# A change to a kernel

A Trainium2 kernel in Tile for eight cores. Each change is traced through the code before it is run; then its result is given, and at the end why.

## The inputs

From the reference program:

~~~python
kernel_name = 'mk_flamingo_gated_d1_seqx_r4_5f0d0f'
~~~

The reference program's inputs, by name, type and shape, before any split over the cores:

~~~text
x: bfloat16 [32, 112, 256]
ctx_1024: bfloat16 [32, 375, 256]
fside_Bx16_0: bfloat16 [32, 16]
g_xattn: bfloat16 [1]
g_ffn: bfloat16 [1]
L0_xattn_ln1_w: bfloat16 [256]
L0_xattn_ln1_b: bfloat16 [256]
L0_xattn_ln2_w: bfloat16 [256]
L0_xattn_ln2_b: bfloat16 [256]
L0_xattn_Wq: bfloat16 [256, 1024]
L0_xattn_Wkv: bfloat16 [256, 2048]
L0_xattn_Wout: bfloat16 [1024, 256]
L0_ffn_w1: bfloat16 [1024, 256]
L0_ffn_b1: bfloat16 [1024]
L0_ffn_w2: bfloat16 [256, 1024]
L0_ffn_b2: bfloat16 [256]
~~~

## The kernel

This version passes the check below.

~~~python
import concourse.bass as bass
import concourse.tile as tile
from concourse import mybir
from concourse.masks import make_identity
CORES = ("core_a", "core_b", "hbm")
BF = mybir.dt.bfloat16
F16 = mybir.dt.float16
F32 = mybir.dt.float32
AF = mybir.ActivationFunctionType
OP = mybir.AluOpType
AX = mybir.AxisListType
NB = 4
S = 112
L = 375
D = 256
H = 16
DH = 64
F = 1024
EPS = 1e-5
MAGIC = 1536.0
GPAD = 8 * S + 16
NWARM = 15
def input_shard_spec():
    return {
        "x": (CORES, None, None),
        "ctx_1024": (CORES, None, None),
        "fside_Bx16_0": (CORES, None),
        "L0_ffn_w1": (CORES, None),
        "L0_ffn_w2": (None, CORES),
    }
def kernel(tc: tile.TileContext, ins: dict, outs: list) -> None:
    nc = tc.nc
    x, ctx, fs = ins["x"], ins["ctx_1024"], ins["fside_Bx16_0"]
    Wq, Wkv, Wout = ins["L0_xattn_Wq"], ins["L0_xattn_Wkv"], ins["L0_xattn_Wout"]
    w1, w2 = ins["L0_ffn_w1"], ins["L0_ffn_w2"]
    out = outs[0]
    V, A, G, PE = nc.vector, nc.scalar, nc.gpsimd, nc.tensor
    with (
        tc.tile_pool(name="cst", bufs=1) as cst,
        tc.tile_pool(name="wk", bufs=2) as wk,
        tc.tile_pool(name="sm", bufs=4) as sm,
        tc.tile_pool(name="pq", bufs=2, space=bass.MemoryType.PSUM) as pq,
        tc.tile_pool(name="pg", bufs=4, space=bass.MemoryType.PSUM) as pg,
    ):
        cx = cst.tile([128, 12, D], BF, name="cx")
        cflat = ctx[:, :, :].rearrange("b l d -> (b l) d")
        xs = cst.tile([S, NB, D], BF, name="xs")
        wkv = cst.tile([128, 2, 2 * H * DH], BF, name="wkv")
        wq = cst.tile([128, 2, H * DH], BF, name="wq")
        w1l = cst.tile([128, D], BF, name="w1l")
        w2l = cst.tile([128, 2, 128], BF, name="w2l")
        wo = cst.tile([128, 8, D], BF, name="wo")
        prm = cst.tile([4, 128], BF, name="prm")
        prm2 = cst.tile([4, 128], BF, name="prm2")
        fsb = cst.tile([128, NB, H], BF, name="fsb")
        gts = cst.tile([128, 2], BF, name="gts")
        b1z = cst.tile([128, F], BF, name="b1z")
        G.memset(b1z[:], 0.0)
        b2b = cst.tile([128, D], BF, name="b2b")
        def load_ctx(g):
            hi = min(3, (1500 - g * 384) // 128)
            nc.sync.dma_start(
                out=cx[:, 3 * g:3 * g + hi, :],
                in_=cflat[g * 384:g * 384 + hi * 128, :].rearrange("(t p) d -> p t d", p=128),
            )
        def load_prm(i):
            nm = ["L0_xattn_ln1_w", "L0_xattn_ln1_b", "L0_xattn_ln2_w", "L0_xattn_ln2_b"][i]
            nc.sync.dma_start(out=(prm, prm2)[i // 2][2 * (i % 2):2 * (i % 2) + 2, :], in_=ins[nm][:].rearrange("(k p) -> k p", p=128))
        load_ctx(0)
        nc.scalar.dma_start(out=wkv[:, :, 0:1024], in_=Wkv[:, 0:1024].rearrange("(k p) n -> p k n", p=128))
        nc.sync.dma_start(out=xs[:], in_=x[:, :, :].rearrange("b s d -> s b d"))
        nc.scalar.dma_start(out=wq[:], in_=Wq[:, :].rearrange("(k p) n -> p k n", p=128))
        for i in range(4):
            load_prm(i)
        nc.sync.dma_start(out=fsb[:].rearrange("p b h -> p (b h)"), in_=fs[:, :].rearrange("b h -> (b h)").partition_broadcast(128))
        nc.scalar.dma_start(out=wkv[:, :, 1024:2048], in_=Wkv[:, 1024:2048].rearrange("(k p) n -> p k n", p=128))
        load_ctx(1)
        nc.sync.dma_start(out=gts[:, 0:1], in_=ins["g_xattn"][:].partition_broadcast(128))
        nc.sync.dma_start(out=gts[:, 1:2], in_=ins["g_ffn"][:].partition_broadcast(128))
        load_ctx(2)
        load_ctx(3)
        nc.sync.dma_start(out=cx[0:92, 11, :], in_=cflat[1408:1500, :])
        nc.sync.dma_start(out=wo[:], in_=Wout[:, :].rearrange("(k p) n -> p k n", p=128))
        nc.sync.dma_start(out=w1l[:], in_=w1[:, :])
        nc.sync.dma_start(out=w2l[:], in_=w2[:, :].rearrange("(k p) n -> p k n", p=128))
        nc.sync.dma_start(out=b1z[0:2, :], in_=ins["L0_ffn_b1"][:].partition_broadcast(2))
        nc.sync.dma_start(out=b2b[:], in_=ins["L0_ffn_b2"][:].partition_broadcast(128))
        pre = cst.tile([128, 1], F32, name="pre")
        V.memset(pre[:], 0.0)
        A.activation(pre[:], pre[:], AF.Exp)
        idb = cst.tile([128, 128], BF, name="idb")
        warm = cst.tile([128, 512], BF, name="warm")
        V.memset(warm[:], 0.0)
        wps2 = pq.tile([128, 2, 512], F32, name="wps", tag="qk")
        wps = wps2[:, 0, :]
        for i in range(NWARM):
            PE.matmul(wps, warm[:, 0:128], warm[:], start=True, stop=True)
        make_identity(nc, idb[:])
        mgc = cst.tile([128, 1], F32, name="mgc")
        V.memset(mgc[:], MAGIC)
        idh = cst.tile([128, 128], F16, name="idh")
        G.tensor_copy(idh[:], idb[:])
        ones = cst.tile([128, 128], F32, name="ones")
        V.memset(ones[:], 1.0)
        mhalf = cst.tile([128, 8], F32, name="mhalf")
        V.memset(mhalf[:], -0.5)
        pT = [[cst.tile([128, 3, GPAD], BF, name=f"pT{i}{g}") for g in range(2)] for i in range(NB)]
        vt = [cst.tile([128, 3, H, DH + 1], BF, name=f"vt{b}") for b in range(NB)]
        tg = cst.tile([128, 2], F32, name="tg")
        znT = cst.tile([128, 2, 1536], BF, name="znT")
        V.memset(znT[:, :, 1500:1536], 0.0)
        def rpow(dst, src, n):
            G.tensor_tensor(out=dst, in0=src, in1=mhalf[0:src.shape[0], 0:n], op=OP.pow)
        mvc = cst.tile([128, 12, 2], F32, name="mvc")
        rc = cst.tile([128, 12], F32, name="rc")
        zc = cx
        def ctx_stats(g):
            for t in range(3 * g, 3 * g + 3):
                n = 92 if t == 11 else 128
                st = sm.tile([128, 6], F32, name="stc")
                V.bn_stats(st[0:n, :], cx[0:n, t, :])
                V.bn_aggr(mvc[0:n, t, :], st[0:n, :])
            parts = [(3 * g, 3, 128)] if g < 3 else [(9, 2, 128), (11, 1, 92)]
            for (t0, nt, n) in parts:
                vv = sm.tile([128, 3], F32, name="vv")
                if g <= 1:
                    V.tensor_scalar(vv[0:n, 0:nt], mvc[0:n, t0:t0 + nt, 1], EPS, None, op0=OP.add)
                else:
                    G.tensor_scalar(vv[0:n, 0:nt], mvc[0:n, t0:t0 + nt, 1], 1.0, EPS, op0=OP.mult, op1=OP.add)
                rpow(rc[0:n, t0:t0 + nt], vv[0:n, 0:nt], nt)
            yield
            for (t0, nt, n) in parts:
                if g > 1:
                    nm = sm.tile([128, 3], F32, name="nm")
                    G.tensor_scalar(nm[0:n, 0:nt], mvc[0:n, t0:t0 + nt, 0], -1.0, 0.0, op0=OP.mult, op1=OP.add)
                    G.tensor_tensor(out=nm[0:n, 0:nt], in0=nm[0:n, 0:nt], in1=rc[0:n, t0:t0 + nt], op=OP.mult)
                for t in range(t0, t0 + nt):
                    if g <= 1:
                        V.tensor_scalar(zc[0:n, t, :], cx[0:n, t, :], mvc[0:n, t, 0:1], rc[0:n, t:t + 1], op0=OP.subtract, op1=OP.mult)
                    else:
                        G.tensor_scalar(zc[0:n, t, :], cx[0:n, t, :], rc[0:n, t:t + 1], nm[0:n, t - t0:t - t0 + 1], op0=OP.mult, op1=OP.add)
        def ctx_T(g):
            for k in range(2):
                tp = pg.tile([128, 384], BF, name="tp", tag="g")
                w = 0
                for j in range(3):
                    t = 3 * g + j
                    n = 92 if t == 11 else 128
                    PE.transpose(tp[:, w:w + n], zc[0:n, t, k * 128:(k + 1) * 128], idb[0:n, 0:n])
                    w += n
                if g == 0 and k == 1:
                    A.activation(znT[:, k, 0:w], tp[:, 0:w], AF.Identity, scale=prc[:, k:k + 1], bias=prc[:, 2 + k:3 + k])
                else:
                    V.tensor_scalar(znT[:, k, g * 384:g * 384 + w], tp[:, 0:w], prc[:, k:k + 1], prc[:, 2 + k:3 + k], op0=OP.mult, op1=OP.add)
                yield
        prc = cst.tile([128, 8], F32, name="prc")
        def params(i):
            pp = wps2[:, 1, 8 * i:8 * i + 2].bitcast(BF)
            PE.transpose(pp, (prm, prm2)[i][:], idb[0:4, 0:4])
            V.tensor_copy(prc[:, 4 * i:4 * i + 4], pp)
        mvx = cst.tile([S, NB, 2], F32, name="mvx")
        zx = cst.tile([S, NB, D], BF, name="zx")
        zxT = cst.tile([128, 2, NB * S], BF, name="zxT")
        def xln():
            st6 = sm.tile([S, NB, 6], F32, name="st6")
            for b in range(2):
                V.bn_stats(st6[:, b, :], xs[:, b, :])
            yield
            for b in range(2, NB):
                V.bn_stats(st6[:, b, :], xs[:, b, :])
            for b in range(NB):
                V.bn_aggr(mvx[:, b, :], st6[:, b, :])
            ve = sm.tile([S, NB], F32, name="ve")
            V.tensor_scalar(ve[:], mvx[:, :, 1], 1.0 + EPS, EPS * EPS, op0=OP.mult, op1=OP.add)
            r2 = sm.tile([S, NB], F32, name="r2")
            rpow(r2[:], ve[:], NB)
            yield
            for b in range(NB):
                V.tensor_scalar(zx[:, b, :], xs[:, b, :], mvx[:, b, 0:1], r2[:, b:b + 1], op0=OP.subtract, op1=OP.mult)
                if b % 2:
                    yield
        qsh = cst.tile([128, 8, NB], F32, name="qsh")
        qsc = cst.tile([128, 8, NB], F32, name="qsc")
        def qparams():
            for half in range(2):
                sl = slice(half * 64, half * 64 + 64)
                V.tensor_copy(qsh[sl, :, :], fsb[sl, :, half::2].rearrange("p b t -> p t b"))
            V.tensor_scalar(qsc[:], qsh[:], 1.0, None, op0=OP.add)
        qT = cst.tile([128, 8, NB * S], BF, name="qT")
        qf = [cst.tile([128, 8, S], F32, name=f"qf{i}") for i in range(1)]
        def xT():
            for k in range(2):
                tp = pg.tile([128, NB * S], BF, name="tp", tag="g")
                for b in range(NB):
                    PE.transpose(tp[:, b * S:(b + 1) * S], zx[:, b, k * 128:(k + 1) * 128], idb[0:S, 0:S])
                V.tensor_scalar(zxT[:, k, :], tp[:], prc[:, 4 + k:5 + k], prc[:, 6 + k:7 + k], op0=OP.mult, op1=OP.add)
                yield
        def qproj(b):
            bank = [pg.tile([128, 512], F32, name="psq", tag="g")[:] for _ in range(2)]
            for m in range(8):
                for k in range(2):
                    PE.matmul(bank[m // 4][:, (m % 4) * S:(m % 4 + 1) * S], wq[:, k, m * 128:(m + 1) * 128],
                              zxT[:, k, b * S:(b + 1) * S], start=(k == 0), stop=(k == 1))
            if b == 0:
                for m in range(8):
                    qo, pi = qT[:, m, b * S:(b + 1) * S], bank[m // 4][:, (m % 4) * S:(m % 4 + 1) * S]
                    if m >= 4:
                        V.tensor_scalar(qo, pi, qsc[:, m, b:b + 1], qsh[:, m, b:b + 1], op0=OP.mult, op1=OP.add)
                    else:
                        A.activation(qo, pi, AF.Identity, scale=qsc[:, m, b:b + 1], bias=qsh[:, m, b:b + 1])
            else:
                f = qf[0]
                for a in range(2):
                    V.tensor_tensor(out=f[:, 4 * a:4 * a + 4, :], in0=bank[a][:, 0:4 * S].rearrange("p (m q) -> p m q", q=S),
                                    in1=qsc[:, 4 * a:4 * a + 4, b:b + 1].to_broadcast([128, 4, S]), op=OP.mult)
                G.tensor_tensor(out=qT[:, :, b * S:(b + 1) * S], in0=f[:], in1=qsh[:, :, b:b + 1].to_broadcast([128, 8, S]), op=OP.add)
            yield
        kT = [cst.tile([128, 8, 378], BF, name=f"kT{b}") for b in range(3)]
        kT.append(kT[0])
        def kproj(b):
            for m in range(8):
                ps = pg.tile([128, 378], F32, name="psk", tag="g")
                for k in range(2):
                    PE.matmul(ps[:], wkv[:, k, m * 128:(m + 1) * 128], znT[:, k, b * L:b * L + 378], start=(k == 0), stop=(k == 1))
                if m % 4 if b else m % 2:
                    V.tensor_copy(kT[b][:, m, :], ps[:])
                else:
                    A.copy(kT[b][:, m, :], ps[:])
                yield
        def vproj(b):
            for t in range(3):
                for n in range(2):
                    ps = pg.tile([128, 512], F32, name="psv", tag="g")
                    for k in range(2):
                        PE.matmul(ps[:], znT[:, k, b * L + 125 * t:b * L + 125 * t + 128],
                                  wkv[:, k, 1024 + n * 512:1024 + (n + 1) * 512], start=(k == 0), stop=(k == 1))
                    src = ps[:].rearrange("p (h d) -> p h d", d=DH)
                    if (2 * t + n not in (0, 1)) if b == 0 else 2 * t + n != 4:
                        A.copy(vt[b][:, t, 8 * n:8 * n + 8, 0:DH], src)
                    else:
                        V.tensor_copy(vt[b][:, t, 8 * n:8 * n + 8, 0:DH], src)
                    yield
        x1 = cst.tile([S, NB, D], F32, name="x1")
        last_exp = []
        def qk_exp(b):
            P = pT[b]
            for g in range(2):
                for t in range(3):
                    qk = pq.tile([128, 2, 512], F32, name="qk", tag="qk")
                    for j in range(4):
                        m = 4 * g + j
                        for par in range(2):
                            sl = slice(par * 64, par * 64 + 64)
                            PE.matmul(qk[:, par, j * S:(j + 1) * S], kT[b][sl, m, 125 * t:125 * t + 128],
                                      qT[sl, m, b * S:(b + 1) * S], start=True, stop=True)
                    e = A.activation(
                        P[g][0:125, t, 0:8 * S].rearrange("p (j r q) -> p r j q", r=2, q=S),
                        qk[0:125, :, 0:4 * S].rearrange("p r (j q) -> p r j q", q=S),
                        AF.Exp, scale=0.125)
                    last_exp[:] = [e]
                    yield
        rsall = cst.tile([S, NB, H], F32, name="rsall")
        def project(b, at):
            tp = pg.tile([128, 8 * S], BF, name="tpa", tag="g")
            for m in range(8):
                PE.transpose(tp[:, m * S:(m + 1) * S], at[:, 2 * m:2 * m + 2, :].rearrange("p h d -> p (h d)"), idb[0:S, 0:S])
            aT = wk.tile([128, 8 * S], BF, name="aT")
            V.tensor_copy(aT[:], tp[:])
            yield
            po = pg.tile([S, D], F32, name="po", tag="g")
            for m in range(8):
                PE.matmul(po[:], aT[:, m * S:(m + 1) * S], wo[:, m, :], start=(m == 0), stop=(m == 7))
            V.scalar_tensor_tensor(out=x1[:, b, :], in0=po[:], scalar=tg[0:S, 0:1], in1=xs[:, b, :], op0=OP.mult, op1=OP.add)
            yield
        def av_out(b):
            P = pT[b]
            at = wk.tile([S, H, DH], BF, name="at")
            for h0, nh in ((0, 6), (6, 5), (11, 5)):
                av = pg.tile([128, 6, DH + 1], F32, name="av", tag="g")
                for i in range(nh):
                    h = h0 + i
                    for t in range(3):
                        PE.matmul(av[:, i, :], P[h // 8][0:125, t, (h % 8) * S:(h % 8) * S + 128],
                                  vt[b][0:125, t, h, :], start=(t == 0), stop=(t == 2))
                rs = rsall[:, b, h0:h0 + nh].unsqueeze(2)
                V.reciprocal(rs, av[0:S, 0:nh, DH:DH + 1])
                V.tensor_tensor(out=at[:, h0:h0 + nh, :], in0=av[0:S, 0:nh, 0:DH],
                                in1=rs.to_broadcast([S, nh, DH]), op=OP.mult)
                yield
            yield from project(b, at)
        wall = cst.tile([128, 8, 512], BF, name="wall")
        wsall = cst.tile([128, 8, 2], F32, name="wsall")
        ws = cst.tile([128, 2], F32, name="ws")
        wloc = cst.tile([128, 512], BF, name="wloc")
        wdq = cst.tile([128, 2], F32, name="wdq")
        wsc = cst.tile([128, 2], F32, name="wsc")
        wcf = cst.tile([128, 3], F32, name="wcf")
        junk = cst.tile([128, F], BF, name="junk")
        def wabs():
            A.activation(junk[:, 0:D], w1l[:], AF.Abs, accum_out=ws[:, 0:1])
            A.activation(junk[:, 0:D], w2l[:].rearrange("p k f -> p (k f)"), AF.Abs, accum_out=ws[:, 1:2])
            gather(wsall[:], ws[:], 4)
            yield
        def wquant():
            red = sm.tile([128, 2], F32, name="red")
            V.tensor_reduce(red[:], wsall[:].rearrange("p r i -> p i r"), axis=AX.X, op=OP.add)
            pt = pg.tile([128, 2], F32, name="pt", tag="g")
            PE.matmul(pt[:], ones[:], red[:], start=True, stop=True)
            V.tensor_scalar(wdq[:], pt[:], 1.0 / (D * F), 1e-5, op0=OP.mult, op1=OP.max)
            V.reciprocal(wsc[:], wdq[:])
            yield
            wh = cst.tile([128, 512], F16, name="wh")
            V.tensor_scalar(wh[:, 0:D], w1l[:], wsc[:, 0:1], MAGIC, op0=OP.mult, op1=OP.add)
            V.tensor_scalar(wh[:, D:2 * D], w2l[:].rearrange("p k f -> p (k f)"), wsc[:, 1:2], MAGIC, op0=OP.mult, op1=OP.add)
            V.tensor_scalar(wh[:], wh[:], MAGIC - 1.0, MAGIC + 1.0, op0=OP.max, op1=OP.min)
            yield
            tp = pg.tile([128, 512], F16, name="tpw", tag="g")
            for k in range(4):
                PE.transpose(tp[:, k * 128:(k + 1) * 128], wh[:, k * 128:(k + 1) * 128], idh[:])
            V.tensor_scalar(wloc[:], tp[:], MAGIC, None, op0=OP.subtract)
            gather(wall[:], wloc[:], 5)
            V.tensor_copy(wcf[:, 0:1], wsc[:, 0:1])
            V.tensor_copy(wcf[:, 1:2], wdq[:, 0:1])
            V.tensor_tensor(out=wcf[:, 2:3], in0=wdq[:, 1:2], in1=tg[:, 1:2], op=OP.mult)
            yield
        oloc = [cst.tile([S, D], BF, name=f"oloc{b}") for b in range(NB)]
        tb2 = cst.tile([128, D], F32, name="tb2")
        icT = [cst.tile([128, S], BF, name=f"icT{i}") for i in range(2)]
        for i in range(2):
            G.memset(icT[i][:], 0.0)
        def ffn(b):
            st = sm.tile([S, 6], F32, name="fst")
            mv = sm.tile([S, 2], F32, name="fmv")
            V.bn_stats(st[:], x1[:, b, :])
            V.bn_aggr(mv[:], st[:])
            c = sm.tile([S, 10], F32, name="fc")
            G.tensor_scalar(c[:, 0:1], mv[:, 1:2], 1.0 + EPS, EPS * EPS, op0=OP.mult, op1=OP.add)
            rpow(c[:, 1:2], c[:, 0:1], 1)
            G.tensor_tensor(out=c[:, 2:3], in0=c[:, 0:1], in1=c[:, 1:2], op=OP.mult)
            G.tensor_tensor(out=c[:, 3:4], in0=c[:, 2:3], in1=wcf[0:S, 0:1], op=OP.mult)
            G.tensor_tensor(out=c[:, 8:9], in0=c[:, 1:2], in1=wcf[0:S, 1:2], op=OP.mult)
            xc = wk.tile([S, D], F32, name="xc")
            V.tensor_scalar(xc[:], x1[:, b, :], mv[:, 0:1], None, op0=OP.subtract)
            V.tensor_reduce(c[:, 4:5], xc[:], axis=AX.X, op=OP.max, apply_absolute_value=True)
            yield
            V.tensor_scalar(c[:, 5:6], c[:, 4:5], 1e-5 * EPS, 1.0 / 127.0, op0=OP.max, op1=OP.mult)
            V.reciprocal(c[:, 6:7], c[:, 5:6])
            icb = sm.tile([S, 2], BF, name="icb")
            G.tensor_tensor(out=icb[:, 0:1], in0=c[:, 6:7], in1=c[:, 3:4], op=OP.mult)
            G.tensor_tensor(out=c[:, 9:10], in0=c[:, 6:7], in1=c[:, 3:4], op=OP.mult)
            G.tensor_tensor(out=icb[:, 1:2], in0=c[:, 9:10], in1=icb[:, 0:1], op=OP.subtract)
            G.tensor_tensor(out=c[:, 7:8], in0=c[:, 5:6], in1=c[:, 8:9], op=OP.mult)
            xqh = wk.tile([S, D], F16, name="xqh")
            V.tensor_scalar(xqh[:], xc[:], c[:, 6:7], MAGIC, op0=OP.mult, op1=OP.add)
            yield
            tp = pg.tile([128, 3 * S], F16, name="tpx", tag="g")
            for k in range(2):
                PE.transpose(tp[:, k * S:(k + 1) * S], xqh[:, k * 128:(k + 1) * 128], idh[0:S, 0:S])
            tpb = tp[0:2, 2 * S:3 * S].bitcast(BF)
            PE.transpose(tpb, icb[:], idb[0:S, 0:S])
            xqT = wk.tile([128, 2 * S], BF, name="xqT")
            V.tensor_scalar(xqT[:], tp[:, 0:2 * S], MAGIC + 127.0, MAGIC, op0=OP.min, op1=OP.subtract)
            A.copy(icT[b % 2][0:2, :], tpb)
            yield
            h = wk.tile([S, F], F32, name="h")
            d = sm.tile([S, 8], F32, name="fd")
            ps = pq.tile([S, F], F32, name="ps1", tag="qk")
            for n in range(2):
                for k in range(2):
                    PE.matmul(ps[:, n * 512:(n + 1) * 512], xqT[:, k * S:(k + 1) * S], wall[:, 4 * n:4 * n + 4, k * 128:(k + 1) * 128],
                              start=(k == 0), stop=False)
            for n in range(2):
                PE.matmul(ps[:, n * 512:(n + 1) * 512], icT[b % 2][:], b1z[:, n * 512:(n + 1) * 512], start=False, stop=True)
            ge = A.activation(h[:], ps[:], AF.Gelu, scale=c[:, 7:8])
            tc.add_manual_dep(ge.ins, last_exp[0].ins.name,
                              mybir.DependencyInfo(mybir.DependencyClass.NoSync, mybir.DependencyReason.DATA), reason="one table switch")
            yield
            V.tensor_reduce(d[:, 1:2], h[:], axis=AX.X, op=OP.max, apply_absolute_value=True)
            yield
            V.tensor_scalar(d[:, 3:4], d[:, 1:2], 1e-5 * EPS ** 0.5, 1.0 / 127.0, op0=OP.max, op1=OP.mult)
            V.reciprocal(d[:, 4:5], d[:, 3:4])
            hqh = wk.tile([S, F], F16, name="hqh")
            if b >= NB - 2:
                V.tensor_scalar(hqh[:], h[:], d[:, 4:5], MAGIC, op0=OP.mult, op1=OP.add)
            else:
                A.activation(hqh[:], h[:], AF.Identity, scale=d[:, 4:5], bias=mgc[0:S, :])
            A.activation(junk[0:S, :], h[:], AF.Square, accum_out=d[:, 0:1])
            G.tensor_scalar(d[:, 0:1], d[:, 0:1], 1.0 / F, EPS, op0=OP.mult, op1=OP.add)
            rpow(d[:, 2:3], d[:, 0:1], 1)
            G.tensor_tensor(out=d[:, 5:6], in0=d[:, 2:3], in1=wcf[0:S, 2:3], op=OP.mult)
            G.tensor_tensor(out=d[:, 6:7], in0=d[:, 3:4], in1=d[:, 5:6], op=OP.mult)
            xb = wk.tile([S, D], F32, name="xb")
            G.tensor_tensor(out=xb[:], in0=x1[:, b, :], in1=tb2[0:S, :], op=OP.add)
            yield
            tp = pg.tile([128, 8 * S], F16, name="tph", tag="g")
            for m in range(8):
                PE.transpose(tp[:, m * S:(m + 1) * S], hqh[:, m * 128:(m + 1) * 128], idh[0:S, 0:S])
            hqT = wk.tile([128, 8 * S], BF, name="hqT")
            V.tensor_scalar(hqT[:], tp[:], MAGIC + 127.0, MAGIC, op0=OP.min, op1=OP.subtract)
            yield
            po = pg.tile([S, D], F32, name="po2", tag="g")
            for m in range(8):
                PE.matmul(po[:], hqT[:, m * S:(m + 1) * S], wall[:, m, 256:512], start=(m == 0), stop=(m == 7))
            yield
            V.scalar_tensor_tensor(out=oloc[b][:], in0=po[:], scalar=d[:, 6:7], in1=xb[:], op0=OP.mult, op1=OP.add)
            yield
        def chain(*gens):
            for g in gens:
                yield from g
        def merge(main, fill, n):
            acc = 0.0
            for _ in main:
                acc += n
                while acc >= 1.0:
                    acc -= 1.0
                    next(fill, None)
            for _ in fill:
                pass
        def run(*gens):
            for g in gens:
                for _ in g:
                    pass
        flags = cst.tile([128, 8], F32, name="flags")
        fcnt = cst.tile([128, 1], F32, name="fcnt")
        fint = cst.tile([128, 1], mybir.dt.int32, name="fint")
        def guard():
            g1 = sm.tile([S, NB * H], F32, name="g1")
            g2 = sm.tile([S, NB * H], F32, name="g2")
            ra = rsall[:].rearrange("p b h -> p (b h)")
            G.tensor_scalar(g1[:], ra, 1e18, None, op0=OP.is_le)
            G.tensor_scalar(g2[:], ra, 1e-18, None, op0=OP.is_ge)
            G.tensor_tensor(out=g1[:], in0=g1[:], in1=g2[:], op=OP.mult)
            pt = pg.tile([128, NB * H], F32, name="gpt", tag="g")
            PE.matmul(pt[:], ones[0:S, :], g1[:], start=True, stop=True)
            V.tensor_reduce(fcnt[:], pt[:], axis=AX.X, op=OP.min)
            gather(flags[:].unsqueeze(2), fcnt[:], NB + 2)
        def guard_result():
            fm = sm.tile([128, 1], F32, name="fm")
            V.tensor_reduce(fm[:], flags[:], axis=AX.X, op=OP.min)
            V.tensor_copy(fint[:], fm[:])
        def slow_attention(b):
            for _ in kproj(b):
                pass
            at = wk.tile([S, H, DH], BF, name="at")
            for h in range(H):
                m, sl = h // 2, slice((h % 2) * 64, (h % 2) * 64 + 64)
                sc = pg.tile([128, 512], F32, name="sc", tag="g")
                PE.matmul(sc[0:S, 0:L], qT[sl, m, b * S:(b + 1) * S], kT[b][sl, m, 0:L], start=True, stop=True)
                mx = sm.tile([S, 2], F32, name="mx")
                V.tensor_reduce(mx[:, 0:1], sc[0:S, 0:L], axis=AX.X, op=OP.max)
                V.tensor_scalar(mx[:, 1:2], mx[:, 0:1], -0.125, None, op0=OP.mult)
                p = wk.tile([S, L], BF, name="ps_", tag="hqh")
                A.activation(p[:], sc[0:S, 0:L], AF.Exp, scale=0.125, bias=mx[:, 1:2])
                tp = pg.tile([128, 3 * S], BF, name="tps", tag="g")
                for t in range(3):
                    PE.transpose(tp[0:125, t * S:(t + 1) * S], p[:, 125 * t:125 * t + 125], idb[0:S, 0:S])
                pt = wk.tile([128, 3 * S], BF, name="pts", tag="hqT")
                V.tensor_copy(pt[0:125, :], tp[0:125, :])
                av = pg.tile([S, DH + 1], F32, name="avs", tag="g")
                for t in range(3):
                    PE.matmul(av[:], pt[0:125, t * S:(t + 1) * S], vt[b][0:125, t, h, :], start=(t == 0), stop=(t == 2))
                rs = sm.tile([S, 1], F32, name="rss")
                V.reciprocal(rs[:], av[:, DH:DH + 1])
                V.tensor_scalar(at[:, h, :], av[:, 0:DH], rs[:], None, op0=OP.mult)
            for _ in project(b, at):
                pass
            for _ in ffn(b):
                pass
        every = cst.tile([S, NB, 8, D], BF, name="every")
        with tc.collective(replica_groups=[list(range(8))], shared_outs=[every[:], wall[:], wsall[:], flags[:]] + [pT[b][0][:] for b in range(NB)], sems=NB + 4) as cc:
            def gather(dst, src, k):
                inc = cc.remote_dma_broadcast_einops(dst, src, remote_sem=cc.sems[k], repeat="R p f -> S p R f")
                cc.wait_inc(cc.sems[k], inc, acquire=[dst])
            def send(b):
                gather(every[:, b], oloc[b][:], b)
                nc.sync.dma_start(out=out[:, :, :].rearrange("(r b) s d -> b s r d", b=NB)[b], in_=every[:, b])
            ET = mybir.EngineType
            with tc.manual_schedule(engines={ET.PE, ET.Activation, ET.DVE}):
                c0 = ctx_stats(0)
                next(c0)
                xg = xln()
                next(xg)
                run(c0)
                next(xg)
                c0t = ctx_T(0)
                params(0)
                next(c0t)
                run(c0t)
                for i in range(4):
                    PE.matmul(wps, warm[:, 0:128], warm[:], start=True, stop=True)
                params(1)
                run(xg)
                kg = kproj(0)
                next(kg), next(kg), next(kg), next(kg)
                xt = xT()
                next(xt)
                run(xt)
                qparams()
                run(kg)
                run(qproj(0))
                for b in range(NB):
                    G.memset(vt[b][:, :, :, DH:DH + 1], 1.0)
                for i in range(NB):
                    for g in range(2):
                        G.memset(pT[i][g][:, :, 8 * S:GPAD], 0.0)
                def go(g, n=1):
                    for _ in range(n):
                        next(g, None)
                def weave(g, h, at):
                    for i, _ in enumerate(g):
                        yield
                        if i in at:
                            go(h)
                wqg = wquant()
                q = [qk_exp(b) for b in range(NB)]
                k = [kg] + [kproj(b) for b in range(1, NB)]
                v = [vproj(b) for b in range(NB)]
                a = [av_out(b) for b in range(NB)]
                f = [ffn(b) for b in range(NB)]
                cs = [ctx_stats(g) for g in range(1, 4)]
                go(cs[0])
                go(q[0], 2)
                run(qproj(1))
                run(cs[0])
                go(v[0]), go(q[0]), go(v[0]), go(q[0]), go(v[0])
                ct = ctx_T(1)
                go(ct), go(v[0]), run(ct)
                A.activation(tg[:], gts[:], AF.Tanh)
                run(wabs())
                go(q[0])
                go(cs[1])
                go(k[1], 2)
                go(v[0]), go(q[0])
                go(cs[2])
                go(k[1], 2)
                run(v[0])
                run(cs[1]), run(cs[2])
                merge(chain(q[1], q[2], q[3]), chain(k[1], ctx_T(2), qproj(2), weave(k[2], wqg, (5, 7)), ctx_T(3), qproj(3), weave(k[3], wqg, (2,))), 2)
                V.tensor_scalar(tb2[:], b2b[:], tg[:, 1:2], None, op0=OP.mult)
                E_ = iter(())
                def keep_warm(n):
                    wt = pg.tile([128, 512], F32, name="wt", tag="g")
                    for _ in range(n):
                        PE.matmul(wt[:], warm[:, 0:128], warm[:], start=True, stop=True)
                for b in range(-1, NB - 1):
                    A1 = a[b + 1]
                    V2 = v[b + 2] if b + 2 < NB else E_
                    F0 = f[b] if b >= 0 else E_
                    Fm = f[b - 1] if b >= 1 else E_
                    F1 = f[b + 1]
                    go(A1, 2)
                    go(Fm)
                    go(A1)
                    go(V2, 3)
                    if b + 2 == NB:
                        keep_warm(3)
                    go(A1)
                    go(V2)
                    if b + 2 == NB:
                        keep_warm(2)
                    run(A1)
                    go(F0)
                    if b + 2 == NB:
                        go(F1)
                    go(Fm)
                    go(V2)
                    go(F0)
                    if b + 2 < NB:
                        go(F1)
                    go(Fm)
                    run(V2)
                    go(F1)
                    if b >= 1:
                        run(Fm)
                        send(b - 1)
                    if b + 2 < NB:
                        go(F0)
                go(f[3])
                guard()
                go(f[2])
                go(f[3])
                go(f[2])
                go(f[3])
                keep_warm(4)
                go(f[2])
                go(f[3])
                go(f[2])
                run(f[2])
                send(2)
                run(f[3])
                send(3)
                guard_result()
            bad = nc.values_load(fint[0:1, 0:1], min_val=0, max_val=S)
            with tc.If(bad < S):
                dst = [pT[b][0][0:S, :, :].rearrange("p t c -> p (t c)")[:, 0:8 * D].rearrange("p (r d) -> p r d", r=8) for b in range(NB)]
                for b in range(NB):
                    slow_attention(b)
                inc = 0
                for b in range(NB):
                    inc += cc.remote_dma_broadcast_einops(dst[b], oloc[b][:], remote_sem=cc.sems[NB + 3], repeat="R p f -> S p R f")
                cc.wait_inc(cc.sems[NB + 3], inc, acquire=dst)
                for b in range(NB):
                    nc.sync.dma_start(out=out[:, :, :].rearrange("(r b) s d -> b s r d", b=NB)[b], in_=dst[b])
~~~

## The check

Each version is built for the chip and then run in the instruction-level simulator with its race detector on. The run must end, and the outputs must be finite and agree with the reference within bounds. A version can fail by a data race, a semaphore race, a deadlock, NaN or inf, wrong values, a read of memory that it has not written, or a refusal by the build. The simulator fills memory that was never written with NaN and refuses most reads of bytes that still belong to an earlier tile. Tile gives a tile its slot at its first write; tiles of one tag take their slots in the order in which the code first writes them, while other ready work may be reordered; a deadlock over slots is found when the kernel is built.

## Change 1, to the kernel above

~~~diff
--- before.py
+++ after.py
@@ -20,6 +20,7 @@
 MAGIC = 1536.0
 GPAD = 8 * S + 16
 NWARM = 15
+SHIFT = 30.0
 def input_shard_spec():
     return {
         "x": (CORES, None, None),
@@ -98,6 +99,8 @@
         make_identity(nc, idb[:])
         mgc = cst.tile([128, 1], F32, name="mgc")
         V.memset(mgc[:], MAGIC)
+        shf = cst.tile([128, 1], F32, name="shf")
+        V.memset(shf[:], -SHIFT)
         idh = cst.tile([128, 128], F16, name="idh")
         G.tensor_copy(idh[:], idb[:])
         ones = cst.tile([128, 128], F32, name="ones")
@@ -235,7 +238,7 @@
                         PE.matmul(ps[:], znT[:, k, b * L + 125 * t:b * L + 125 * t + 128],
                                   wkv[:, k, 1024 + n * 512:1024 + (n + 1) * 512], start=(k == 0), stop=(k == 1))
                     src = ps[:].rearrange("p (h d) -> p h d", d=DH)
-                    if (2 * t + n not in (0, 1)) if b == 0 else 2 * t + n != 4:
+                    if (2 * t + n not in (0, 1)) if b == 0 else b > 1 and 2 * t + n != 4:
                         A.copy(vt[b][:, t, 8 * n:8 * n + 8, 0:DH], src)
                     else:
                         V.tensor_copy(vt[b][:, t, 8 * n:8 * n + 8, 0:DH], src)
@@ -256,7 +259,7 @@
                     e = A.activation(
                         P[g][0:125, t, 0:8 * S].rearrange("p (j r q) -> p r j q", r=2, q=S),
                         qk[0:125, :, 0:4 * S].rearrange("p r (j q) -> p r j q", q=S),
-                        AF.Exp, scale=0.125)
+                        AF.Exp, scale=0.125, bias=shf[0:125, :])
                     last_exp[:] = [e]
                     yield
         rsall = cst.tile([S, NB, H], F32, name="rsall")
@@ -365,26 +368,40 @@
             h = wk.tile([S, F], F32, name="h")
             d = sm.tile([S, 8], F32, name="fd")
             ps = pq.tile([S, F], F32, name="ps1", tag="qk")
+            split = b == NB - 1
+            hs = [slice(0, 512), slice(512, 1024)] if split else [slice(0, F)]
             for n in range(2):
                 for k in range(2):
                     PE.matmul(ps[:, n * 512:(n + 1) * 512], xqT[:, k * S:(k + 1) * S], wall[:, 4 * n:4 * n + 4, k * 128:(k + 1) * 128],
                               start=(k == 0), stop=False)
-            for n in range(2):
                 PE.matmul(ps[:, n * 512:(n + 1) * 512], icT[b % 2][:], b1z[:, n * 512:(n + 1) * 512], start=False, stop=True)
-            ge = A.activation(h[:], ps[:], AF.Gelu, scale=c[:, 7:8])
-            tc.add_manual_dep(ge.ins, last_exp[0].ins.name,
-                              mybir.DependencyInfo(mybir.DependencyClass.NoSync, mybir.DependencyReason.DATA), reason="one table switch")
-            yield
-            V.tensor_reduce(d[:, 1:2], h[:], axis=AX.X, op=OP.max, apply_absolute_value=True)
-            yield
+            for a in hs:
+                ge = A.activation(h[:, a], ps[:, a], AF.Gelu, scale=c[:, 7:8])
+                tc.add_manual_dep(ge.ins, last_exp[0].ins.name,
+                                  mybir.DependencyInfo(mybir.DependencyClass.NoSync, mybir.DependencyReason.DATA), reason="one table switch")
+            yield
+            V.tensor_reduce(d[:, 1:2], h[:, hs[0]], axis=AX.X, op=OP.max, apply_absolute_value=True)
             V.tensor_scalar(d[:, 3:4], d[:, 1:2], 1e-5 * EPS ** 0.5, 1.0 / 127.0, op0=OP.max, op1=OP.mult)
+            if split:
+                V.tensor_reduce(d[:, 1:2], h[:, hs[1]], axis=AX.X, op=OP.max, apply_absolute_value=True)
+                V.tensor_scalar(d[:, 3:4], d[:, 1:2], 1.0 / 127.0, d[:, 3:4], op0=OP.mult, op1=OP.max)
+            yield
             V.reciprocal(d[:, 4:5], d[:, 3:4])
             hqh = wk.tile([S, F], F16, name="hqh")
-            if b >= NB - 2:
+            def square():
+                for i, a in enumerate(hs):
+                    A.activation(junk[0:S, a], h[:, a], AF.Square, accum_out=d[:, (0, 7)[i]:(0, 7)[i] + 1])
+            if split:
+                V.tensor_scalar(hqh[:, hs[0]], h[:, hs[0]], d[:, 4:5], MAGIC, op0=OP.mult, op1=OP.add)
+                square()
+                A.activation(hqh[:, hs[1]], h[:, hs[1]], AF.Identity, scale=d[:, 4:5], bias=mgc[0:S, :])
+                G.tensor_tensor(out=d[:, 0:1], in0=d[:, 0:1], in1=d[:, 7:8], op=OP.add)
+            elif b == NB - 2:
                 V.tensor_scalar(hqh[:], h[:], d[:, 4:5], MAGIC, op0=OP.mult, op1=OP.add)
+                square()
             else:
                 A.activation(hqh[:], h[:], AF.Identity, scale=d[:, 4:5], bias=mgc[0:S, :])
-            A.activation(junk[0:S, :], h[:], AF.Square, accum_out=d[:, 0:1])
+                square()
             G.tensor_scalar(d[:, 0:1], d[:, 0:1], 1.0 / F, EPS, op0=OP.mult, op1=OP.add)
             rpow(d[:, 2:3], d[:, 0:1], 1)
             G.tensor_tensor(out=d[:, 5:6], in0=d[:, 2:3], in1=wcf[0:S, 2:3], op=OP.mult)
@@ -392,11 +409,13 @@
             xb = wk.tile([S, D], F32, name="xb")
             G.tensor_tensor(out=xb[:], in0=x1[:, b, :], in1=tb2[0:S, :], op=OP.add)
             yield
-            tp = pg.tile([128, 8 * S], F16, name="tph", tag="g")
-            for m in range(8):
-                PE.transpose(tp[:, m * S:(m + 1) * S], hqh[:, m * 128:(m + 1) * 128], idh[0:S, 0:S])
             hqT = wk.tile([128, 8 * S], BF, name="hqT")
-            V.tensor_scalar(hqT[:], tp[:], MAGIC + 127.0, MAGIC, op0=OP.min, op1=OP.subtract)
+            nh = 8 // len(hs)
+            for i in range(len(hs)):
+                tp = pg.tile([128, nh * S], F16, name="tph", tag="g")
+                for m in range(nh):
+                    PE.transpose(tp[:, m * S:(m + 1) * S], hqh[:, (nh * i + m) * 128:(nh * i + m + 1) * 128], idh[0:S, 0:S])
+                V.tensor_scalar(hqT[:, nh * i * S:nh * (i + 1) * S], tp[:], MAGIC + 127.0, MAGIC, op0=OP.min, op1=OP.subtract)
             yield
             po = pg.tile([S, D], F32, name="po2", tag="g")
             for m in range(8):
@@ -427,8 +446,8 @@
             g1 = sm.tile([S, NB * H], F32, name="g1")
             g2 = sm.tile([S, NB * H], F32, name="g2")
             ra = rsall[:].rearrange("p b h -> p (b h)")
-            G.tensor_scalar(g1[:], ra, 1e18, None, op0=OP.is_le)
-            G.tensor_scalar(g2[:], ra, 1e-18, None, op0=OP.is_ge)
+            G.tensor_scalar(g1[:], ra, 1e30, None, op0=OP.is_le)
+            G.tensor_scalar(g2[:], ra, 1e-30, None, op0=OP.is_ge)
             G.tensor_tensor(out=g1[:], in0=g1[:], in1=g2[:], op=OP.mult)
             pt = pg.tile([128, NB * H], F32, name="gpt", tag="g")
             PE.matmul(pt[:], ones[0:S, :], g1[:], start=True, stop=True)
@@ -535,60 +554,28 @@
                 go(k[1], 2)
                 run(v[0])
                 run(cs[1]), run(cs[2])
-                merge(chain(q[1], q[2], q[3]), chain(k[1], ctx_T(2), qproj(2), weave(k[2], wqg, (5, 7)), ctx_T(3), qproj(3), weave(k[3], wqg, (2,))), 2)
+                merge(chain(q[1], q[2], q[3]), chain(k[1], ctx_T(2), qproj(2), weave(k[2], wqg, (5, 7)), ctx_T(3), qproj(3), weave(k[3], wqg, (2,)),
+                                                     a[0], v[1]), 2.3)
                 V.tensor_scalar(tb2[:], b2b[:], tg[:, 1:2], None, op0=OP.mult)
-                E_ = iter(())
                 def keep_warm(n):
                     wt = pg.tile([128, 512], F32, name="wt", tag="g")
                     for _ in range(n):
                         PE.matmul(wt[:], warm[:, 0:128], warm[:], start=True, stop=True)
-                for b in range(-1, NB - 1):
-                    A1 = a[b + 1]
-                    V2 = v[b + 2] if b + 2 < NB else E_
-                    F0 = f[b] if b >= 0 else E_
-                    Fm = f[b - 1] if b >= 1 else E_
-                    F1 = f[b + 1]
-                    go(A1, 2)
-                    go(Fm)
-                    go(A1)
-                    go(V2, 3)
-                    if b + 2 == NB:
-                        keep_warm(3)
-                    go(A1)
-                    go(V2)
-                    if b + 2 == NB:
-                        keep_warm(2)
-                    run(A1)
-                    go(F0)
-                    if b + 2 == NB:
-                        go(F1)
-                    go(Fm)
-                    go(V2)
-                    go(F0)
-                    if b + 2 < NB:
-                        go(F1)
-                    go(Fm)
-                    run(V2)
-                    go(F1)
-                    if b >= 1:
-                        run(Fm)
-                        send(b - 1)
-                    if b + 2 < NB:
-                        go(F0)
-                go(f[3])
-                guard()
-                go(f[2])
-                go(f[3])
-                go(f[2])
-                go(f[3])
-                keep_warm(4)
-                go(f[2])
-                go(f[3])
-                go(f[2])
-                run(f[2])
-                send(2)
-                run(f[3])
-                send(3)
+                plan = """
+                    f0 f0 V2 V2 V2 A1 A1 A1 f0 V2 A1 f0 A1 V2 V2
+                    f1 f0 f1 A2 A2 A2 f0 f1 V3 A2 f1 f0 V3 A2
+                    f2 V3 f0 f1 f2 V3 V3 V3 f0 f0 s0 A3 A3 A3 f1 f2 A3 f2 f1 A3
+                    f3 f1 f3 f2 f1 f1 s1 f3 g f2 f3 f2 f3 f2 f3 f2 f2 s2 f3 f3 f3 f3 s3
+                """
+                for step in plan.split():
+                    if step == "g":
+                        guard()
+                    elif step[0] == "w":
+                        keep_warm(int(step[1]))
+                    elif step[0] == "s":
+                        send(int(step[1]))
+                    else:
+                        next({"f": f, "V": v, "A": a}[step[0]][int(step[1])], None)
                 guard_result()
             bad = nc.values_load(fint[0:1, 0:1], min_val=0, max_val=S)
             with tc.If(bad < S):
~~~

### Trace

1. The diff, in order.
 - `SHIFT = 30.0`; new one-column F32 tile `shf`, memset by V to -30.
 - vproj: the `vt[1]` copies move from mostly ACT to all V.
 - qk_exp: `bias=shf[0:125, :]`.
 - ffn: `hs` gives two halves for b = 3. The b1z matmul moves into the n loop; Gelu, max, hqh, square and transposes go per half; `d[:, 7:8]` comes into use; `tph` becomes two tiles of tag "g".
 - guard: bounds become 1e30 and 1e-30.
 - Schedule: `a[0]` and `v[1]` join the merge at rate 2.3, and the loop and tail become a `plan` string.

2. `shf`: does anything read it before the write? `V.memset(shf[:], -SHIFT)` comes before the manual schedule, hence before the first `qk_exp`. Bias is a [125,1] SBUF operand starting at partition 0, and the Trainium skill's ScalarE page allows a per-partition pointer bias. Written and read under one name.

3. Shift and guard in numbers. For small logits, the row sum is about 375·e^-30 = 3.5e-11, and its reciprocal about 2.9e10, inside [1e-30, 1e30]. The ones column of `vt` carries the same factor, so `at` divides it out. A sum above 1e-30 sits well over the smallest normal bf16 near 1e-38, so relative precision stays. A row outside the bounds still sends the kernel to `slow_attention`, which subtracts its own maximum. Finite and equivalent.

4. vproj condition: for b = 0 the old test applies. For b = 1, `b > 1 and ...` is False, so V copies all six. For b = 2, 3 it is unchanged. Every block of `vt` is still written once.

5. The merge: could an exp be traced before its inputs? Fill lengths: k[1] 4 left, ctx_T(2) 2, qproj(2) 1, k[2] 8, ctx_T(3) 2, qproj(3) 1, k[3] 8, a[0] 5, v[1] 6; sum 37.
 - q[1] starts with m 0–3 of k[1] done. Its g = 1 begins at main step 4, after floor(6.9) = 6 fills; the four k[1] fills are in.
 - q[2] begins at main step 7, after floor(13.8) = 13 fills: 4+2+1 = 7, then six blocks of k[2], enough for m 0–3. g = 1 starts at step 10 after 20 fills, k[2] ended at 15.
 - q[3] begins at step 13 after 27 fills; k[3] is fills 19–26. `kT[3]` is `kT[0]`, whose readers in q[0] were traced before (2+1+1+1+1 = 6 steps).
 - a[0] is fills 27–31, with `vt[0]` finished by `run(v[0])`, and pT[0] by q[0]. v[1] ends at fill 37, by main step 17.
 
 wquant steps run at k[2] indices 5 and 7 and k[3] index 2, so `wall` and `wcf` are traced before any ffn.

6. Does the plan give each generator enough steps? ffn yields nine times: xc, xqh, tpx, ps1, max, hqh, hqT, po2, final. Counting tokens: f0 has 4 + 3 + 3 = 10; f1 4 + 3 + 3; f2 4 + 6; f3 3 + 3 + 4. A1, A2, A3 have five each; V2 and V3 six each. Step 9 writes `oloc`, and s0, s1, s2, s3 each follow the tenth step of their own ffn. A1 follows v[1] (merge), A2 follows all of V2, and A3 starts after the sixth V3. f1, f2, f3 begin after the fifth A1, A2, A3, so `x1` is written first. `g` comes after the last A3, so all of `rsall` exists.

7. Can tag "g" (four slots) deadlock under fixed PE, ACT and DVE order? Only a tile kept across a yield can do it: po2 is written in step 8 and read in step 9. All others in the plan (av, tpa, po, psv, tpx, tph, gpt) are written and read within one step.
 - f0: between steps 8 and 9 stand `f1 f2 V3 V3 V3`. f1 is its step 5 (no PSUM tile), f2 its step 2 (none), the three V3 take one tile each. po2 plus three is at most four slots; the next "g" tile is A3's av, after f0's ninth step. It fits.
 - f1: between lie f3 step 2 and f2 step 5, no tile. f2: only f3 step 6, no tile. f3: nothing.
 
 No fifth tile is needed before a release.

8. Tag "qk" has two slots of two banks. ps1 is filled and consumed by Gelu in one step; its order behind the qk tiles holds, since all exps are traced earlier. No qk or ps1 tile spans a yield.

9. wk tags, two slots. `h` lives steps 4–6: f0's 6 precedes f1's 4, f1's 6 precedes f2's 4, f2's 6 precedes f3's 4. `xb` lives 6–9: f0's 9 precedes f1's 6; f1's 9 precedes f2's 6; f2 and f3 overlap, two. xc, xqh, xqT, hqh, hqT each span adjacent steps with at most two alive. `at` ends at A step 4 before the next A. sm tags have four, and four ffns use fc and fd.
 `icT[b % 2]`: f2 rewrites row 0–1 at its step 3, long after f0's step 4, and the dependency is tracked.

10. Split Gelu: is it a bank conflict? Each n block of ps is 512 fp32, one whole bank. The order is now k = 0 with start, k = 1, bias with stop, per bank. Gelu of half 0 reads bank 0 while PE writes bank 1. The Trainium skill's PSUM page places collisions on the same bank and quadrant; these differ. Each bank's start flag clears only its own bank.

11. Split max: half 0 gives `d3 = max(m0, eps)/127`, then `d1` is rewritten and `d3 = max(m1/127, d3)`. The scalar pointer and output coincide at [S,1]; one element per partition, and the earlier V writes are ordered by tracked dependencies. Immediate first and F32 pointer second are ordinary V scalars. Correct value.

12. Squares: `fd` has eight columns, so 7 is in range and otherwise unused. ACT writes columns 0 and 7 before G adds them, then G scales by 1/F. hqh halves come from V and ACT; both cover 512 columns. Transposes i = 0 take blocks 0–3, i = 1 blocks 4–7, each tile 4·112·2 = 896 B. hqT columns 0–447 and 448–895 are complete. For b = 2 and b < 2 the old pair of branches is reproduced.

13. Names: `a` inside ffn and square is local, so the plan's list `a` is untouched. No "w" token occurs, hence keep_warm is merely unused. Collectives keep order s0, s1, guard, s2, s3 with the same semaphore indices, the same on every core. In the `If`, slow_attention calls the same ffn, with every name defined.

14. Weighing: the riskiest place is po2 of f0 held across three V3 tiles; `V3 V3 V3 f0` closes it within four slots. The second is the q[2] start, closed by 13 fills. No fault emerged; residual risk lies in the merged timing of the collectives. The forecast is a pass.

Verdict before the run: it passes the check (chance of passing: 85 in 100).

### Result

The version passed the check.

## Why change 1 passed

A near version produced NaN or inf:

~~~text
concourse.bass_interp.WorkerFailure: Worker process crashed during simulation: 1 (exit code 1), 2 (exit code 1), 3 (exit code 1), 4 (exit code 1), 5 (exit code 1), 6 (exit code 1), 7 (exit code 1), 8 (exit code 1)
Worker 1 raised bass_rust.NonfiniteError: dt.float32@qk_381_set:[[1024, 125], [512, 2], [1, 448]]_acted has 16815 nonfinite elements, 15.013392857142858%
(The other workers' errors are in this exception's `raised`, and on stderr.)
~~~

From that version to this one (the hunks that bear on the fault; 4 others are left out):

~~~diff
--- before.py
+++ after.py
@@ -21,4 +21,5 @@
 GPAD = 8 * S + 16
 NWARM = 15
+SHIFT = 30.0
 def input_shard_spec():
     return {
@@ -99,4 +100,6 @@
         mgc = cst.tile([128, 1], F32, name="mgc")
         V.memset(mgc[:], MAGIC)
+        shf = cst.tile([128, 1], F32, name="shf")
+        V.memset(shf[:], -SHIFT)
         idh = cst.tile([128, 128], F16, name="idh")
         G.tensor_copy(idh[:], idb[:])
@@ -257,5 +260,5 @@
                         P[g][0:125, t, 0:8 * S].rearrange("p (j r q) -> p r j q", r=2, q=S),
                         qk[0:125, :, 0:4 * S].rearrange("p r (j q) -> p r j q", q=S),
-                        AF.Exp, scale=0.125 * 60)
+                        AF.Exp, scale=0.125, bias=shf[0:125, :])
                     last_exp[:] = [e]
                     yield
@@ -428,6 +447,6 @@
             g2 = sm.tile([S, NB * H], F32, name="g2")
             ra = rsall[:].rearrange("p b h -> p (b h)")
-            G.tensor_scalar(g1[:], ra, 1e18, None, op0=OP.is_le)
-            G.tensor_scalar(g2[:], ra, 1e-18, None, op0=OP.is_ge)
+            G.tensor_scalar(g1[:], ra, 1e30, None, op0=OP.is_le)
+            G.tensor_scalar(g2[:], ra, 1e-30, None, op0=OP.is_ge)
             G.tensor_tensor(out=g1[:], in0=g1[:], in1=g2[:], op=OP.mult)
             pt = pg.tile([128, NB * H], F32, name="gpt", tag="g")
~~~

The near version breaks at the exponential, which subtracts no row maximum before `P` is written. `AF.Exp, scale=0.125, bias=shf[0:125, :]` keeps its argument small, and `shf` holds -30 from `V.memset(shf[:], -SHIFT)`.

The rule is arithmetic from the code: fp32 exp overflows above about 88.7. The near version has `scale=0.125 * 60`, a factor of 7.5, and no bias. A raw score above about 11.8 then gives inf. The message counts 16815 nonfinite values among 125·2·448 = 112000, which is 15.01%, in the activation result from a `qk` tile.

With 0.125, a score of 11.8 becomes about 1.5, and -28.5 after the bias. The shifted version would overflow only above a scaled logit of about 118.7. The constant factor e^-30 cancels, because the ones column of `vt` carries it into the row sum. The kernel before the change had the same 0.125, and that factor protected it.

`guard` cannot prevent the message: it reads `rsall`, which is filled after the exponentials. Its new bounds 1e30 and 1e-30 leave room for the shift, since 375 terms near e^-30 have a reciprocal of about 2.85e10. The old bounds with the shift were not run.

On a chip. No chip run of this version is shown, and a pass in the simulator leaves that open.

The trace in hindsight. The forecast was right. Step 3 decided the numerical part: the shift cancels and the reciprocal of the row sum stays inside the new bounds. It says "Finite and equivalent" without setting the exponent against the fp32 overflow point, which is where the near version fails. Steps 5 to 7 decided the schedule: 37 fills, ten tokens for each ffn, and po2 plus three psv tiles in four slots all recount as stated. Step 3 assumed "small logits", which the printed inputs do not state; the pass shows that no exponential overflowed on the check's data, not that the logits are small, since a row outside the bounds would have gone to `slow_attention`. The pass also settles the doubt in step 14 about the collectives' timing, in the simulator only.

To carry over. When a change alters the scale or bias of an exponential that subtracts no row maximum, work out the argument at which fp32 overflows before checking the later guard, because that guard runs after the exponential.
